# A change to a kernel

A Trainium2 kernel in Tile. Each change is traced through the code before it is run; then its result is given, and at the end why.

## The inputs

From the reference program:

~~~python
kernel_name = 'mk_sandwich_d1_jaxref_r8_52352d'
_drawn_inputs = setup_inputs
def setup_inputs(seed: int=0):
    np.random.seed(seed)
    _w = jnp.asarray
    def _L0_attn_setup():
        import jax, jax.numpy as jnp
        import numpy as np
        import math
        B, T, E = (2, 256, 256)
        G, QPG, D = (4, 4, 128)
        def sinusoidal_pe(t, d, dtype):
            pos = jnp.arange(t, dtype=jnp.float32)[:, None]
            i = jnp.arange(0, d, 2, dtype=jnp.float32)
            inv_freq = jnp.exp(-(jnp.log(10000.0) * i / d))
            ang = pos * inv_freq
            pe = jnp.zeros((t, d), dtype=jnp.float32)
            pe = pe.at[:, 0::2].set(jnp.sin(ang)).at[:, 1::2].set(jnp.cos(ang))
            return pe.astype(dtype)
        key = jax.random.key(seed)
        ks = jax.random.split(key, 6)
        s = lambda fan_in: 1.0 / math.sqrt(fan_in)
        return {'x': jax.random.normal(ks[0], (B, T, E), dtype=jnp.float32), 'wq': jax.random.uniform(ks[1], (E, G * QPG * D), jnp.float32, -s(E), s(E)), 'bq': jax.random.uniform(ks[2], (G * QPG * D,), jnp.float32, -s(E), s(E)), 'wkv': jax.random.uniform(ks[3], (E, 2 * G * D), jnp.float32, -s(E), s(E)), 'bkv': jax.random.uniform(ks[4], (2 * G * D,), jnp.float32, -s(E), s(E)), 'wo': jax.random.uniform(ks[5], (G * QPG * D, E), jnp.float32, -s(G * QPG * D), s(G * QPG * D))}
    _L0_attn_in = _L0_attn_setup()
    def _L0_ffn_setup():
        import jax, jax.numpy as jnp
        import numpy as np
        H = 256
        F = 176
        E = 64
        TOP_K = 6
        CAP = 64
        SCALE = 1.0
        F_SH = 2 * F
        B, S = (1, 256)
        key = jax.random.key(seed)
        ks = jax.random.split(key, 8)
        s = 0.02
        return {'hidden_states': jax.random.normal(ks[0], (B, S, H), jnp.float32), 'gate_w': jax.random.normal(ks[1], (E, H), jnp.float32) * s, 'w_gate': jax.random.normal(ks[2], (E, H, F), jnp.float32) * s, 'w_up': jax.random.normal(ks[3], (E, H, F), jnp.float32) * s, 'w_down': jax.random.normal(ks[4], (E, F, H), jnp.float32) * s, 'sh_gate': jax.random.normal(ks[5], (F_SH, H), jnp.float32) * s, 'sh_up': jax.random.normal(ks[6], (F_SH, H), jnp.float32) * s, 'sh_down': jax.random.normal(ks[7], (H, F_SH), jnp.float32) * s}
    _L0_ffn_in = _L0_ffn_setup()
    _d = {'L0_attn_x': _L0_attn_in['x'], 'L0_attn_wq': _L0_attn_in['wq'], 'L0_attn_bq': _L0_attn_in['bq'], 'L0_attn_wkv': _L0_attn_in['wkv'], 'L0_attn_bkv': _L0_attn_in['bkv'], 'L0_attn_wo': _L0_attn_in['wo'], 'L0_ffn_gate_w': _L0_ffn_in['gate_w'], 'L0_ffn_w_gate': _L0_ffn_in['w_gate'], 'L0_ffn_w_up': _L0_ffn_in['w_up'], 'L0_ffn_w_down': _L0_ffn_in['w_down'], 'L0_ffn_sh_gate': _L0_ffn_in['sh_gate'], 'L0_ffn_sh_up': _L0_ffn_in['sh_up'], 'L0_ffn_sh_down': _L0_ffn_in['sh_down']}
    _x0 = _d['L0_attn_x']
    _d['L0_attn_x'] = jax.random.normal(jax.random.fold_in(jax.random.key(seed), 1), (8, 512, 256), dtype=_x0.dtype)
    del _x0
    return _d
def setup_inputs(seed=0):
    import zlib
    import numpy as np
    out = dict(_drawn_inputs(seed))
    spreads = {}
    factors = {'L0_attn_bq': 2.822,
     'L0_ffn_gate_w': 3.506,
     'L0_ffn_w_gate': 2.861,
     'L0_ffn_w_up': 2.748,
     'L0_ffn_w_down': 2.758}
    for name, (base, spread) in spreads.items():
        noise = np.random.default_rng([zlib.crc32(name.encode()), seed]).standard_normal(out[name].shape)
        drawn = base * np.exp(spread * noise) if base else spread * noise
        out[name] = jnp.asarray(drawn.astype(out[name].dtype))
    for name, factor in factors.items():
        out[name] = (out[name] * factor).astype(out[name].dtype)
    return out
~~~

## The kernel

This version passes the check below. Parts that the changes do not touch are left out, as marked.

~~~python
import itertools
import math
from contextlib import ExitStack
import concourse.bass as bass
import concourse.tile as tile
from concourse import mybir
from concourse._compat import with_exitstack
from concourse.bass import ds, ts
from concourse.masks import make_identity
F32 = mybir.dt.float32
U32 = mybir.dt.uint32
I32 = mybir.dt.int32
# ... lines 13 to 16 left out
P = 128
B, T, E = 8, 512, 256
NT = B * T
NI = T // P
BS = 32
HALF = P // 2
NB = 5
NC = E // P
G, QPG, D = 4, 4, 128
NH = G * QPG
NX, F, TOPK, CAP = 64, 176, 6, 64
FC = F // 2
NM = NX // 2
FSH = 2 * F
SH_CHUNKS = [(0, 128), (128, 128), (256, 96)]
EPS = 1e-5
NEG = -3.0e38
BIG = 3.0e38
ROW = E + NX
WARM = 14
EARLY = 5
ET_ROWS = EARLY * T
# ... lines 39 to 44 stand in the diff
    nc = tc.nc
    PSUM = bass.MemoryType.PSUM
    const = ctx.enter_context(tc.tile_pool(name="const", bufs=1))
    dram = ctx.enter_context(tc.tile_pool(name="dram", bufs=1, space=bass.MemoryType.DRAM))
    small = ctx.enter_context(tc.tile_pool(name="small", bufs=4))
    ps_s = ctx.enter_context(tc.tile_pool(name="ps_s", bufs=3, space=PSUM))
    ps_m = ctx.enter_context(tc.tile_pool(name="ps_m", bufs=3, space=PSUM))
    ps_o = ctx.enter_context(tc.tile_pool(name="ps_o", bufs=1, space=PSUM))
    ex_d = [dram.tile([P, QPG, NB * HALF], F32, tag=f"ex{n}_d", name=f"ex{n}_d") for n in range(2)]
    exr_d = [dram.tile([P, NI, NC * NI * BS], F32, tag=f"exr{n}_d", name=f"exr{n}_d") for n in range(2)]
    x1_d = dram.tile([NT, E], F32, tag="x1_d", name="x1_d")
    xg_d = dram.tile([ET_ROWS + 1, ROW], F32, tag="xg_d", name="xg_d")
# ... lines 57 to 62 stand in the diff
    make_identity(nc, ident)
    mhalf = const.tile([P, NI], F32, tag="mhalf", name="mhalf")
    nc.gpsimd.memset(mhalf, -0.5)
    mhalf_abs = const.tile([P, NI], F32, tag="mhalf_abs", name="mhalf_abs")
    nc.gpsimd.memset(mhalf_abs, 0.5)
    def norm_scales(tiles, name, order=range(NI)):
        n = len(tiles)
        st = small.tile([P, n, 6], F32, tag="st", name=f"st_{name}")
        for i in order:
            nc.vector.bn_stats(st[:, i, :], tiles[i])
# ... lines 73 to 90 left out
    def rows_of(d, first):
        return d[first : first + T, :].rearrange("(i p) e -> p i e", p=P)
    def normalize(dst, src, mv, rs, i):
        nc.vector.tensor_scalar(dst, src, mv[:, i, 0:1], rs[:, i : i + 1], ALU.subtract, ALU.mult)
    def on_act(dst, src):
        nc.scalar.copy(dst, src)
    def on_dve(dst, src):
        nc.vector.tensor_copy(dst, src)
    def transpose_rows(dst, rows, name):
        for c in range(NC):
            pt = ps_s.tile([P, T], F32, tag="s", name=f"pt_{name}_{c}")
            for i in range(NI):
                nc.tensor.transpose(pt[:, ts(i, P)], rows[:, i, ts(c, P)], ident)
            (on_act, on_dve)[c](dst[:, c, :], pt)
    readings, next_rows = [], []
    def exchange_rows(dst, rows, blocks, ex):
# ... lines 107 to 109 left out
        for a in range(NI):
            nc.sync.dma_start(out=ex[:, a, :].rearrange("(k s) f -> s k f", s=BS),
                              in_=blocks[ts(a, BS)].rearrange("s k c i t -> s k (c i t)"))
        readings.append(lambda: nc.sync.dma_start(out=dst().rearrange("p a c i t -> p (a c i t)"),
                                                  in_=ex.rearrange("p a f -> p (a f)")))
    def in_order(xt, c):
        return xt[:, c, :] if len(xt.shape) == 3 else xt[:, :, c, :, :].rearrange("p a i t -> p i a t")
    def as_taken(out, xt):
        return out if len(xt.shape) == 3 else out.rearrange("p (i a t) -> p i a t", i=NI, a=NI)
    with ExitStack() as part:
        def pool(name, bufs):
            return part.enter_context(tc.tile_pool(name=name, bufs=bufs))
        wpool = pool("weights", 1)
        p1 = pool("p1", 1)
        p2 = pool("p2", 2)
# ... lines 125 to 128 left out
        def load(ap, shape, name):
            t = wpool.tile(shape, F32, tag=name, name=name)
            nc.sync.dma_start(out=t, in_=ap)
            return t
        def load_x(b):
            t = p2.tile([P, NI, E], F32, tag="x", name=f"x_{b}")
            rows = x[ts(b, T), :].rearrange("(i p) e -> p i e", p=P)
# ... lines 136 to 144 left out
            nc.tensor.matmul(warm[:, :P], lhsT=ident, rhs=ident, start=True, stop=True)
        wkv_sb = wpool.tile([P, NC, G, 2, D], F32, tag="wkv_sb", name="wkv_sb")
        for c in range(NC):
            (nc.sync, nc.scalar)[c].dma_start(out=wkv_sb[:, c], in_=wkv[ts(c, P), :].rearrange("p (g k d) -> p g k d", g=G, k=2))
        wq_first = wpool.tile([P, NC, QPG * D], F32, tag="wq_sb0", name="wq_sb0")
        nc.scalar.dma_start(out=wq_first, in_=wq[:, : QPG * D].rearrange("(c p) n -> p c n", p=P))
        bk_sb = load(bk_t, [D, G], "bk_sb")
        bq_sb = load(bq_t, [D, NH], "bq_sb")
        pe_sb = load(pe_t, [D, T], "pe_sb")
# ... lines 154 to 160 stand in the diff
            nc.sync.dma_start(out=t[:, :, FSH:],
                              in_=gate_wt.rearrange("(c p) n -> p c n", p=P)[:, :, ts(half, NX // 2)])
        sd_sb = wpool.tile([P, len(SH_CHUNKS), E], F32, tag="sd_sb", name="sd_sb")
        for n, (f0, fw) in enumerate(SH_CHUNKS):
            nc.sync.dma_start(out=sd_sb[:fw, n, :], in_=sh_down_t[ds(f0, fw), :])
        mask = wpool.tile([P, T], F32, tag="mask", name="mask")
        nc.gpsimd.memset(mask, 0.0)
        for h in range(QPG):
            square = mask[ts(h, BS), T - BS :]
            nc.gpsimd.affine_select(out=square, in_=square, pattern=[[-1, BS]], compare_op=ALU.is_ge,
                                    fill=NEG, base=0, channel_multiplier=1)
        weighed = [wpool.tile([P, NB + 1, NI, 2, BS], F32, tag=f"e{at}", name=f"e{at}") for at in range(2)]
        identb = wpool.tile([P, P], BF16, tag="identb", name="identb")
        nc.vector.tensor_copy(identb, ident)
        sorting = p3.tile([P, 2 * (CAP + T // 2) + T // 2], F32, tag="wgu_late", name="sorting", bufs=1)
        keyrow = sorting[:, 2 * (CAP + T // 2) :]
        offs = wpool.tile([P, 1], F32, tag="offs", name="offs")
        own = wpool.tile([P, 1], F32, tag="own", name="own")
        ones = wpool.tile([P, P], BF16, tag="ones", name="ones")
        upto = wpool.tile([P, P], BF16, tag="upto", name="upto")
        places = wpool.tile([P, CAP], F32, tag="places", name="places")
        turn = wpool.tile([1, NM], F32, tag="turn", name="turn")
        def constants():
            for half in range(2):
                nc.gpsimd.iota(keyrow[ts(half, NX), :], pattern=[[-1, T // 2]], base=NT - half * (T // 2),
                               channel_multiplier=0, allow_small_or_imprecise_dtypes=True)
            for odd in range(2):
                nc.gpsimd.memset(offs[ts(odd, CAP), :], float(NT + odd * (ET_ROWS + CAP)))
                nc.gpsimd.iota(own[ts(odd, CAP), :], pattern=[[0, 1]], base=0, channel_multiplier=1,
# ... lines 190 to 200 left out
        def zeros():
            zero = p1.tile([P, ROW], F32, tag="hid", name="zero")
# ... lines 203 to 205 left out
            yield
            for r in range(ET_ROWS + CAP, 2 * (ET_ROWS + CAP), P):
                n = min(P, 2 * (ET_ROWS + CAP) - r)
                nc.sync.dma_start(out=y_d[r : r + n, :], in_=zero[:n, :E])
                yield
        NK = B * NH
        seqs = {}
        live = {}
        po = {}
        def prepare(b):
            s = seqs[b] = {"kt": {}, "v": {}}
# ... lines 217 to 220 left out
            def normal():
                mv, rs = s.pop("scales")
                s["xn"] = p1.tile([P, NI, E], F32, tag="xn", name=f"xn_{b}")
                for i in range(NI):
                    normalize(s["xn"][:, i, :], s["x"][:, i, :], mv, rs, i)
            def turn():
                if 0 < b <= EARLY + 1:
                    blocks = p1.tile([P, NI, NC, NI, BS], F32, tag="y", name=f"xb_a{b}")
                    def rows():
                        s["rows"] = p1.tile([P, NI, NC, NI, BS], F32, tag="y", name=f"xr_a{b}")
                        return s["rows"]
                    exchange_rows(rows, s["xn"], blocks, exr_d[0])
                    return
                s["xnt"] = p2.tile([P, NC, T], F32, tag="xnt", name=f"xnt_{b}")
                transpose_rows(s["xnt"], s["xn"], f"a{b}")
            def sort():
                s["xnt"] = p2.tile([P, NC, T], F32, tag="xnt", name=f"xnt_{b}")
                for c in range(NC):
                    nc.gpsimd.tensor_copy(as_taken(s["xnt"][:, c, :], s["rows"]), in_order(s["rows"], c))
            yield rows
            yield scales
            yield normal
            yield turn
            if 0 < b <= EARLY + 1:
                yield sort
        def keys(b, g):
            s = seqs[b]
            pk = bank([P, T], f"pk_{b}_{g}")
            for c in range(NC):
                nc.tensor.matmul(pk, lhsT=wkv_sb[:, c, g, 0, :], rhs=s["xnt"][:, c, :], start=c == 0, stop=c == NC - 1)
            kt = s["kt"][g] = p2.tile([D, T], F32, tag="kt", name=f"kt_{b}_{g}")
            nc.vector.scalar_tensor_tensor(kt, pk, bk_sb[:, g : g + 1], pe_sb, ALU.add, ALU.add)
        def values(b, g, n):
            s = seqs[b]
# ... lines 255 to 262 left out
        def group_step(k):
            b, n = divmod(k, NH)
            g, step = n // QPG + 1, n % QPG
# ... lines 266 to 279 left out
        def queries(k):
            half, pair = divmod(k, 2)
# ... lines 282 to 307 left out
        def sides_of(t, c):
            tiles = t[:, c, :].rearrange("p (u v) -> p u v", v=P)
# ... lines 310 to 322 left out
        def product(out, factor, first=False, last=False):
            nc.tensor.matmul(out, lhsT=factor[0], rhs=factor[1], start=first, stop=last, skip_group_check=True)
        def ask(k):
            group, pair = k // QPG + 1, k % QPG // 2
# ... lines 327 to 346 left out
            tiles = pe_sb.rearrange("d (u v) -> d u v", v=P)
# ... lines 348 to 368 left out
        def ask_fourth(k):
            l = asked[k]
            product(l["back"][:, 1], l["f"][4], last=True)
        def answer_fourth(k):
            l = asked.pop(k)
            total(l, 1, 0, l["back"][:, 1])
        by_rows = {}
        def rows_at(k):
            flat = p2.tile([P, NB * 2 * P], F32, tag="rows", name=f"by_rows_{k}")
            nc.gpsimd.memset(flat, 0.0)
            by_rows[k], first = [], 0
            for n, _ in units_of(k)[3]:
                w = key_blocks(n) * P
                by_rows[k].append(flat[:, first : first + 2 * w].rearrange("p (r c t) -> p r c t", r=2, t=BS))
                first += 2 * w
# ... lines 384 to 387 left out
        def blocks_of(k, q):
# ... lines 389 to 391 left out
            first = NI * (end - key_blocks(row // 2))
            return weighed[k % 2].rearrange("p j a r t -> p (j a) r t")[:, first : first + row + 1, r, :]
        def scores(k, q):
            b, g, m, _ = units_of(k)
# ... lines 396 to 401 left out
            psc = ps_s.tile([P, T], F32, tag="s", name=f"psc_{k}_{q}")
            nc.tensor.matmul(psc[:, :w], lhsT=halves[k // 2][:, at, :, :].rearrange("d h t -> d (h t)"),
                             rhs=seqs[b]["kt"][g][:, :w], start=True, stop=True)
            e = blocks_of(k, q)
            nc.vector.tensor_tensor_reduce(
                out=e, in0=psc[:, :w].rearrange("p (c t) -> p c t", t=BS),
                in1=mask[:, T - w :].rearrange("p (c t) -> p c t", t=BS), scale=-1.0 / math.sqrt(D), scalar=BIG,
# ... lines 409 to 419 left out
        def placed(k):
            first = 0
            for n, end in units_of(k)[3]:
                count = key_blocks(n)
                yield n, end, first, count
                first += count
        def turned(k):
            eb = p2.tile([P, NI, NB, 2, BS], F32, tag="eb", name=f"eb_{k}")
            for _, end, first, count in placed(k):
                nc.vector.transpose(eb[:, :, first : first + count, :, :].rearrange("p a j r t -> p j a r t"),
                                    weighed[k % 2][:, end - count : end, :, :, :])
            ex = ex_d[k % 2]
            for h in range(QPG):
                nc.sync.dma_start(out=ex[:, h, :].rearrange("(a s) f -> s a f", s=BS),
                                  in_=eb[ts(h, BS)].rearrange("s a j r t -> s a (j r t)"))
            while readings:
                readings.pop()()
            l = live[k]
            l["et"] = p2.tile([P, QPG, NB, HALF], F32, tag="et", name=f"et_{k}")
            nc.sync.dma_start(out=l["et"].rearrange("s h j f -> s (h j f)"), in_=ex.rearrange("p h f -> p (h f)"))
            while next_rows:
                next_rows.pop()()
        def turned_at_once(k, evictions=(on_act, on_dve) * 2):
            l = live[k]
            et = l["et"] = p2.tile([P, QPG, NB, HALF], F32, tag="et", name=f"et_{k}")
            rows = et.rearrange("p h j (r t) -> p (j r) h t", t=BS)
            terms = [by_rows[k][u][:, r, ts(j, NI), :].rearrange("p c t -> p (c t)")
                     for u, (_, _, _, count) in enumerate(placed(k)) for j in range(count) for r in range(2)]
            for n in range(0, len(terms), NI):
                some = terms[n : n + NI]
                pt = ps_s.tile([P, NI, QPG, BS], F32, tag="s", name=f"pe_{k}_{n}")
                for at, e in enumerate(some):
                    nc.tensor.transpose(pt[:, at, :, :].rearrange("p h t -> p (h t)"), e, ident)
                evictions[n // NI](rows[:, n : n + len(some), :, :], pt[:, : len(some), :, :])
        def mix(k):
            b, g, m, _ = units_of(k)
            et = live.pop(k)["et"]
            pav = [bank([P, QPG, 2, HALF], f"pav_{k}")] * 2
            if k == NK - 1:
                pav[1] = bank([P, QPG, 2, HALF], f"pav_{k}_1")
            for n, _, first, count in placed(k):
                for j in range(count):
# ... lines 462 to 472 stand in the diff
                    nc.scalar.activation(ao, pav[n // NI][:, :, n % 2, :], AF.Identity, bias=bias)
        results = {}
        def tiles_at(j):
            return (1, 2) if j % 2 else (0, 3)
        def project(j, i):
# ... lines 478 to 498 stand in the diff
        def best(dst, src):
            for r in range(0, CAP, 8):
                nc.vector.max(dst[:, r : r + 8], src)
                if r + 8 < CAP:
                    nc.vector.match_replace(out=src, in_to_replace=dst[:, r : r + 8], in_values=src,
                                            imm_value=0.0)
                yield
        def route(b, xg, l):
            lg = l.pop("lg")
            pg = bank([P, NI, NX], f"pg_{b}")
            for i in range(NI):
                nc.tensor.transpose(pg[:, i, :], lg[:, ts(i, P)], ident[:NX, :NX])
            most = small.tile([P, NI], F32, tag="most", name=f"most_{b}")
            nc.vector.tensor_reduce(most, pg, AX.X, ALU.max, negate=True)
            sc = p1.tile([P, NI, NX], F32, tag="sc", name=f"sc_{b}")
# ... lines 514 to 517 left out
            yield
# ... lines 519 to 521 left out
            left = p1.tile([P, NI, NX], F32, tag="sc", name=f"left_{b}")
# ... lines 523 to 526 left out
            yield
# ... lines 528 to 531 left out
            chosen = p1.tile([P, NI, NX], BF16, tag="chosen", name=f"chosen_{b}")
            nc.vector.tensor_scalar(chosen, left, 0.0, None, ALU.is_lt)
            if b >= EARLY:
                yield
                pp = bank([P, NI + 1, NX], f"pp_{b}")
                for i in range(NI + 1):
                    terms = [(ones, j) for j in range(i)] + [(upto, i)] * (i < NI)
                    for n, (w, j) in enumerate(terms):
# ... lines 540 to 542 left out
                at = table["places"] = p1.tile([P, NI, NX], F32, tag="sc", name=f"places_{b}")
                nc.vector.tensor_add(at, pp[:, :NI, :], base.unsqueeze(1).to_broadcast([P, NI, NX]))
                nc.vector.tensor_mul(at, at, chosen)
                if b + 1 < B:
                    table["base"] = p1.tile([P, NX], F32, tag="base", name=f"base_{b + 1}", bufs=2)
# ... lines 548 to 550 left out
                yield
                return
            nc.sync.dma_start(out=rows_of(xg_d, b * T), in_=xg[:, :, :ROW])
            yield
            pc = bank([P, 2, P], f"pc_{b}")
            for j in range(NI):
                nc.tensor.matmul(pc[ts(j // 2, NX), j % 2, :], lhsT=chosen[:, j, :], rhs=identb,
# ... lines 558 to 562 left out
            nc.vector.scalar_tensor_tensor(now[:, CAP:], keyrow, float(-b * T), pc.rearrange("p j t -> p (j t)"),
                                           ALU.add, ALU.mult)
            keyed[0] = keys_at(b + 1)
            yield
            yield from best(keyed[0][:, :CAP], now)
        def tables():
            room = p2.tile([P, T], F32, tag="gt", name="tables", bufs=1)
# ... lines 570 to 575 left out
            first = room[:NX, 2 * CAP : 3 * CAP]
            yield
            for n, _ in enumerate(best(first, both)):
                if n % 2:
                    yield
            pk = bank([P, NM], "pslot")
            cols = ident[:NX, :NX].rearrange("p (m k) -> p k m", k=2)
            for odd in range(2):
                nc.tensor.matmul(pk[ts(odd, CAP), :], lhsT=first, rhs=cols[:, odd, :], start=True, stop=True)
# ... lines 585 to 589 left out
            idx = p1.tile([P, NM, 2], U32, tag="idx", name="idx")
# ... lines 591 to 593 left out
        def free_slots():
            first, both = table["first"], table["room"][:NX, : 2 * CAP]
# ... lines 596 to 697 left out
        def marks(m, scores, places_, name, pool, tag):
            at = small.tile([P, 2, NI, 2], F32, tag="at", name=f"at_{name}")
# ... lines 700 to 702 left out
            shape = [P, NI, 2, CAP]
# ... lines 704 to 716 left out
        def turn_scores(marked, name, pool, tag, bufs=None):
# ... lines 718 to 723 left out
        def experts():
# ... lines 725 to 727 left out
            for m in range(NM + 5):
# ... lines 729 to 740 left out
                if m >= 2:
                    next(later, None)
                if m == NM + 4:
                    pairs["all"] = True
                yield
        def output(b, y, x1):
# ... lines 747 to 750 left out
            yield
# ... lines 752 to 755 left out
            yield
            nc.sync.dma_start(out=rows_of(out, b * T), in_=x1)
            yield
        def finish(b, tags):
            ys = [q.tile([P, NI, E], F32, tag=tag, name=f"y{n}_{b}") for n, (q, tag) in enumerate(tags[:2])]
            for k in range(2):
                nc.scalar.dma_start(out=ys[k], in_=rows_of(y_d, k * (ET_ROWS + CAP) + b * T))
                yield
# ... lines 764 to 766 left out
            yield
            yield from output(b, ys[0], x1)
# ... lines 769 to 772 left out
        def shared(b, xt2, l, tags="mmmmmm"):
            hid = p1.tile([P, len(SH_CHUNKS), T], F32, tag="hid", name=f"hid_{b}")
            tags, todo = iter(tags), {}
            def part(py, n, tiles=range(NI)):
                fw = SH_CHUNKS[n][1]
                for i in tiles:
                    nc.tensor.matmul(py[i // 2][:, i % 2, :], lhsT=hid[:fw, n, ts(i, P)], rhs=sd_sb[:fw, n, :],
                                     start=n == 2 and i % 2 == 0, stop=False, skip_group_check=True)
            def late(py):
                l["y"] = p1.tile([P, NI, E], F32, tag="y", name=f"y_{b}")
                for i in range(NI):
                    nc.tensor.matmul(py[i // 2][:, i % 2, :], lhsT=l["gt"][:, ts(i, P)], rhs=l["dd"], start=False,
                                     stop=True, skip_group_check=True)
                    if i % 2:
                        on_act(l["y"][:, i - 1 : i + 1, :], py[i // 2])
                nc.sync.dma_start(out=rows_of(ly_d, b * T - ET_ROWS), in_=l["y"])
            l |= {"late": late, "part": part, "hidden": lambda n: todo.pop(n)()}
            for n, (f0, fw) in reversed(list(enumerate(SH_CHUNKS))):
                mw = min(P, fw + NX // 2)
                pgu = []
                for w_sb, name in ((sg_sb, "psg"), (su_sb, "psu")):
                    tag = next(tags)
                    pp = (bank([P, T], f"{name}_{b}_{n}") if tag == "m" else
                          ps_s.tile([P, T], F32, tag=tag, name=f"{name}_{b}_{n}"))
                    for c in range(NC):
                        nc.tensor.matmul(as_taken(pp[:mw, :], xt2), lhsT=w_sb[:, c, ds(f0, mw)], rhs=in_order(xt2, c),
                                         start=c == 0, stop=c == NC - 1)
                    pgu.append(pp)
                gs = (p2.tile([P, T], F32, tag="qt", name=f"gs_{b}_{n}") if b == B - 2 and n == 0 else
                      p2.tile([P, T], F32, tag="gs", name=f"gs_{b}_{n}", bufs=1))
                if b < B - 1:
                    nc.scalar.activation(gs[:fw, :], pgu[0][:fw, :], AF.Tanh, scale=0.5)
                if fw < P:
                    l["lg"] = p1.tile([NX, T], F32, tag="y", name=f"lg_{b}")
                    on_act(l["lg"][: NX // 2, :], pgu[0][fw:, :])
                    on_act(l["lg"][NX // 2 :, :], pgu[1][fw:, :])
                if b == B - 1:
# ... lines 810 to 814 left out
                yield
                if b != B - 2 or n == 2:
                    todo.pop(n)()
                    yield
            if b >= B - 2:
                return
            def products(i, py, first, last):
                for n, (f0, fw) in enumerate(SH_CHUNKS):
                    nc.tensor.matmul(py, lhsT=hid[:fw, n, ts(i, P)], rhs=sd_sb[:fw, n, :], start=first and n == 0,
                                     stop=last and n == len(SH_CHUNKS) - 1, skip_group_check=True)
            y = l["y"] = p1.tile([P, NI, E], F32, tag="y", name=f"y_{b}")
            for n in range(2):
                py = bank([P, 2, E], f"py_{b}_{n}")
                for k in range(2):
                    i = 2 * n + k
                    products(i, py[:, k, :], k == 0, b < EARLY)
                    if b >= EARLY:
                        nc.tensor.matmul(py[:, k, :], lhsT=l["gt"][:, ts(i, P)], rhs=l["dd"], start=False, stop=True,
                                         skip_group_check=True)
                on_act(y[:, ts(n, 2), :], py)
            yield
# ... lines 836 to 844 stand in the diff
            def scales(src, name):
                l["scales"] = norm_scales(tiles_of(src), f"{name}{b}")
            def residual_sums():
                mv, rs = l.pop("scales")
                shift = shifts(mv, rs, f"o{b}") if b < EARLY else None
                for i in range(NI):
                    if b < EARLY:
                        scale_on_act(l["o"][:, i, :], l["o"][:, i, :], rs, shift, i)
                    else:
                        normalize(l["o"][:, i, :], l["o"][:, i, :], mv, rs, i)
                for i in range(NI):
                    nc.gpsimd.tensor_add(xt[:, i, :], xt[:, i, :], l["o"][:, i, :])
            def store():
                (nc.scalar if b < EARLY else nc.sync).dma_start(out=rows_of(x1_d, b * T), in_=xt)
            def rows():
                mv, rs = l.pop("scales")
                l["xg"] = p1.tile([P, NI, ROW], F32, tag="xg", name=f"xg_{b}")
                shift = shifts(mv, rs, f"f{b}") if b < EARLY else None
                for i in range(NI):
                    if b < EARLY and i % 2:
                        scale_on_act(l["xg"][:, i, :E], xt[:, i, :], rs, shift, i)
                    else:
                        normalize(l["xg"][:, i, :E], xt[:, i, :], mv, rs, i)
            def turn():
                if b < EARLY - 1:
                    l["xt2"] = p1.tile([P, NI, NC, NI, BS], F32, tag="xt2", name=f"xt2_{b}")
                    blocks = p1.tile([P, NI, NC, NI, BS], F32, tag="xn", name=f"xb_f{b}")
                    exchange_rows(lambda: l["xt2"], l["xg"], blocks, exr_d[1])
                    return
                l["xt2"] = p1.tile([P, NC, T], F32, tag="xt2", name=f"xt2_{b}")
                transpose_rows(l["xt2"], l["xg"], f"f{b}")
            def gate():
                l["r"] = route(b, l["xg"], l)
                next(l["r"])
            def shared_gate():
                l["f"] = shared(b, l["xt2"], l, "mmmmss" if b == B - 2 else "msmsms")
                next(l["f"])
            def go(which, n=1):
                return lambda: [next(l[which]) for _ in range(n)]
            steps = {
                "2D": copies, "3M": lambda: scales(l["o"], "o"), "4A": residual_sums,
                "5M": lambda: scales(xt, "f"), "5B": store, "6A": rows,
                "6M": turn, "7A": shared_gate, "7B": go("f"), "8A": gate,
                "8D": go("r"), "9D": go("r"),
            }
            def choice_behind(steps):
                choose, then = steps.pop("8D"), steps.get("9A", lambda: None)
                return steps | {"9A": lambda: (choose(), then())}
            if b == B - 2:
                steps["6D"] = steps.pop("6M")
            if b < B - 2:
                steps |= {"9A": go("f"), "9B": go("f"), "11A": go("f"), "11B": go("f")}
            if b < EARLY:
                steps |= {"10A": go("r"), "10D": go("r", 2),
                          "11D": go("r", 2), "12A": go("f"), "12D": go("r", 2), "13A": go("f"), "13D": go("r", 2)}
                steps["7M"], steps["7D"] = steps.pop("7A"), steps.pop("7B")
                if b == EARLY - 1:
                    steps["6D"] = steps.pop("6M")
                    return choice_behind(steps)
                steps = choice_behind(steps)
                return {
                    f"{int(at[:-1]) + (int(at[:-1]) > 6)}{at[-1]}": step for at, step in steps.items()}
            def mark():
                l["marks"] = marks(table["m"], l["xg"][:, :, E:ROW], table["places"], b, p1, "y")
            def gather_rows():
                gather("late", [(l["xg"], l["marks"][0])])
                l["gt"] = turn_scores(l.pop("marks")[1], b, *((p1, "xn") if b == EARLY else (p2, "gt", 1)))
            def begin_output():
                x1 = residual(b, p1, "xn") if b == EARLY else xt
                l["out"] = output(b, l["y"], x1)
                next(l["out"])
# ... lines 916 to 918 left out
            steps = choice_behind(steps) | {
                "10A": go("r"), "10B": mark, "10D": gather_rows, "11D": lambda: gate_up("late"),
                "12A": lambda: gate_up_hidden("late"), "12D": lambda: turn_hidden("late"), "13A": down_late,
            }
            if b < B - 2:
                return steps | {"13B": go("f"), "13D": lambda: [next(l["f"]), begin_output()],
                                "14B": go("out"), "15A": go("out")}
            steps["l"] = l
            steps["shared"], steps["output"] = go("f"), lambda: next(l["out"]) if "out" in l else begin_output()
            return steps
        def last_part(before):
            b, xt, sums = B - 1, seqs[B - 1]["x"], po.pop(B - 1)
# ... lines 931 to 933 left out
            mv, rs = norm_scales([sums[i // 2][:, i % 2, :] for i in range(NI)], f"o{b}", (3, 2, 0, 1))
            next(other["f"])
            xt2 = p2.tile([P, NC, T], F32, tag="rows", name=f"xt2_{b}")
# ... lines 937 to 943 left out
            other["part"](py6, 2)
# ... lines 945 to 947 left out
            xg = p1.tile([P, NI, ROW], F32, tag="xg", name=f"xg_{b}")
            for i in range(NI):
                if i % 2:
                    scale_on_act(xg[:, i, :E], xt[:, i, :], rs, fshift, i)
                else:
                    normalize(xg[:, i, :E], xt[:, i, :], mv, rs, i)
            other["hidden"](1)
            transpose_rows(xt2, xg, f"f{b}")
            for i in range(NI):
                nc.gpsimd.tensor_scalar(xt[:, i, :], xt[:, i, :], shift[:, i : i + 1], 1.0, ALU.add, ALU.mult)
            other["part"](py6, 0)
            f = shared(b, xt2, l, "msmsms")
            next(f)
            other["part"](py6, 1)
            r = route(b, xg, l)
            next(r)
            other["late"](py6)
            next(r)
            next(r)
            next(f)
            next(f)
            next(r)
            marked = marks(table["m"], xg[:, :, E:ROW], table["places"], b, p2, "xnt")
            next(f)
            next(f)
            gather("late", [(xg, marked[0])])
            gt = turn_scores(marked[1], b, p2, "kt")
            gate_up("late")
            output6()
            py = l["py"] = [ps_o.tile([P, 2, E], F32, tag=f"o{n}", name=f"py_{b}_{n}") for n in range(2)]
            l["part"](py, 2)
            l["part"](py, 1)
            gate_up_hidden("late")
            next(f)
            output6()
            turn_hidden("late")
            l["part"](py, 0, (0, 1))
            output6()
            down("late")
            l["part"](py, 0, (2, 3))
            for i in range(NI):
                nc.tensor.matmul(py[i // 2][:, i % 2, :], lhsT=gt[:, ts(i, P)], rhs=pairs["late"]["dd"],
                                 start=False, stop=True, skip_group_check=True)
            return py, xt
        def last_output(py, x1):
            b = B - 1
# ... lines 994 to 1007 left out
            y = p2.tile([P, NI, E], F32, tag="xnt", name=f"y_{b}")
# ... lines 1009 to 1020 left out
        def finish_early():
            rows = [finish(b, EARLY_TAGS + [[(p1, "xn"), (p2, "xnt")][b % 2]]) for b in range(EARLY)]
            def at(n, mixed):
                for b, first in reversed(list(enumerate(FINISHED_AT))):
                    if first <= n <= first + 3 if mixed else n in (first, first + 2):
                        next(rows[b])
            return at
        units = list(prepare(0))
        assert len(units) == 4
        for u in units[:2]:
            u()
        constants()
        for u in units[2:]:
            u()
        keys(0, 0)
        queries(0)
# ... lines 1037 to 1043 stand in the diff
        def side(s, place):
            behind.pop(f"{s}{place}", lambda: None)()
        for k in range(NK):
            b, s = divmod(k, NH)
            active = k >= EARLY * NH + 14
            if k == NK - 5:
                rows_at(NK - 2)
                rows_at(NK - 1)
            scores(k, 3)
            scores(k, 2)
# ... lines 1054 to 1059 stand in the diff
                next(routed, None)
            scores(k, 1)
            scores(k, 0)
            if in_pairs(k - 1):
                answer(k - 1)
            if in_pairs(k - 2):
                answer_fourth(k - 2)
            quiet = in_pairs(k) and not (b and s in ((10, 12) if b < EARLY else (12,)))
            if quiet:
                projections(k)
                ask(k)
            if k == NK - 1:
                projections(k)
                turned_at_once(k - 1, (on_dve,) * NI)
# ... lines 1074 to 1079 stand in the diff
            if k < NK - 1 and not quiet:
                projections(k)
            side(s, "B")
            asked_for = {2: (4, 5), 3: (6,), 4: (7,)}.get(k, (k + 2,) if JOINED_TO * QPG <= k + 2 < NK else ())
            if active and s == 3:
                for q in asked_for:
                    queries(q)
                asked_for = ()
            if active and not finishing:
                next(routed, None)
            if s == 9 and b <= EARLY + 1:
                next(ahead)()
            for q in asked_for:
                queries(q)
            if in_pairs(k):
                if not quiet:
                    ask(k)
                ask_sum(k)
            if in_pairs(k - 1):
                ask_rest(k - 1)
            if finishing:
                finish_at(k - finishing, True)
            side(s, "M")
# ... lines 1103 to 1108 stand in the diff
                ask_fourth(k - 1)
            if b <= EARLY and s == 8:
                next(ahead)()
            if active and not finishing:
                next(routed, None)
            for _ in range((0, 0, 1, 1, 1, 1, 0, 0, 0, 0, 0, 0, 2, 2, 2, 2, 2, 2, 2, 2, 2, 1, 1)[k] if k < NH + 7 else 0):
                next(zeroing, None)
            if k in (1, 4, 7, 10):
                join_heads({1: 2, 4: 3, 7: 0, 10: 1}[k])
            if k == 2 or s == 11 and b < EARLY:
                join_rows(b + 1 if s == 11 else 0)
            if k == FIRST_FREE:
                work = table["work"]
                table["rest"] = nc.values_load(work[0:1, 0:1], min_val=0, max_val=NM - 1)
                table["m"] = nc.values_load(work[0:1, 1:2], (ET.DVE, ET.SP), min_val=0, max_val=NM - 1)
                pairs["late"] = {"m": table["m"], "wgu_at": {"tag": "wgu_late", "bufs": 1},
                                 "wd_at": {"tag": "wd_late", "bufs": 1}}
                load_gate_up("late")
            if k == FIRST_FREE + 2:
# ... lines 1128 to 1133 stand in the diff
            if s in ((6, 8, 9) if b == EARLY + 1 else (10,) if b <= EARLY else ()):
                next(ahead)()
            if k not in (2, 3):
                group_step(k)
            twice = active and k > EARLY * NH + NH
            if twice and not finishing:
                next(routed, None)
            if finishing:
                finish_at(k - finishing, False)
# ... lines 1143 to 1145 left out
        for i in tiles_at(NK // 2 - 2):
            project(NK // 2 - 2, i)
        turned_at_once(NK - 1)
        mix(NK - 1)
        for i in reversed(tiles_at(NK // 2 - 1)):
            project(NK // 2 - 1, i)
        sums, *last = last_part(behind)
        order.close()
        with tc.For_i(0, table["rest"], 1) as n:
# ... lines 1155 to 1159 left out
            for b in range(EARLY, B):
                q, tag = [(p1, "hid"), (wpool, "e0"), (wpool, "e1")][b - EARLY]
                xg = q.tile([P, NI, LROW], F32, tag=tag, name=f"rest_xg_{b}")
                nc.sync.dma_start(out=xg, in_=rows_of(lxg_d, b * T - ET_ROWS))
                q, tag = [(p1, "y"), (p2, "x"), (p1, "xt2")][b - EARLY]
                mark, marked = marks(m, xg[:, :, E:ROW], xg[:, :, ROW:], f"rest_{b}", q, tag)
                parts.append((xg, mark))
                gts.append(turn_scores(marked, f"rest_{b}", p2, *(("kt",) if b > EARLY else ("gt", 1))))
# ... lines 1168 to 1172 left out
            for i in range(NI):
                nc.tensor.matmul(sums[i // 2][:, i % 2, :], lhsT=gts[-1][:, ts(i, P)], rhs=pairs["late"]["dd"],
                                 start=False, stop=True, skip_group_check=True)
            for b in range(EARLY, B - 1):
                y = p2.tile([P, NI, E], F32, tag="xnt", name=f"rest_y_{b}")
                nc.sync.dma_start(out=y, in_=rows_of(ly_d, b * T - ET_ROWS))
                for i in range(NI):
                    py = bank([P, E], f"rest_py_{b}_{i}")
                    nc.tensor.matmul(py, lhsT=gts[b - EARLY][:, ts(i, P)], rhs=pairs["late"]["dd"], start=True, stop=True)
                    nc.vector.tensor_add(y[:, i, :], y[:, i, :], py)
                nc.sync.dma_start(out=rows_of(ly_d, b * T - ET_ROWS), in_=y)
                for _ in output(b, y, residual(b, p1, "xn")):
                    pass
        with tc.manual_schedule(engines={ET.PE, ET.DVE, ET.Activation, ET.Pool, ET.SP}):
            last_output(sums, *last)
def _positions():
    import numpy as np
    f = np.float32
    inv = np.exp(-(np.log(f(10000.0)) * np.arange(0, D, 2, dtype=f) / f(D))).astype(f)
    ang = np.arange(T, dtype=f)[:, None] * inv
    pe = np.zeros((T, D), f)
    pe[:, 0::2], pe[:, 1::2] = np.sin(ang), np.cos(ang)
    return pe.T
def kernel(**inputs):
# ... lines 1197 to 1200 left out
    bkv = a["L0_attn_bkv"].reshape(G, 2, D)
    ins = {
        "x": a["L0_attn_x"].reshape(NT, E),
        "wq": a["L0_attn_wq"],
        "bq_t": a["L0_attn_bq"].reshape(NH, D).T,
        "wkv": a["L0_attn_wkv"],
        "bk_t": bkv[:, 0].T,
        "bv": bkv[:, 1].reshape(G * D),
        "wo": a["L0_attn_wo"],
# ... lines 1210 to 1220 left out
    for name, v in ins.items():
        v = np.ascontiguousarray(v)
        arrays[f"in_{name}"] = v
        args.append(nc.dram_tensor(f"in_{name}", v.shape, mybir.dt.from_np(v.dtype), kind="ExternalInput").ap())
# ... lines 1225 to 1229 left out
~~~

## The check

Each version is built for the chip and then run in the instruction-level simulator with its race detector on. The run must end, and the outputs must be finite and agree with the reference within bounds. A version can fail by a data race, a semaphore race, a deadlock, NaN or inf, wrong values, a read of memory that it has not written, or a refusal by the build. The simulator fills memory that was never written with NaN and refuses most reads of bytes that still belong to an earlier tile. Tile gives a tile its slot at its first write; tiles of one tag take their slots in the order in which the code first writes them, while other ready work may be reordered; a deadlock over slots is found when the kernel is built.

## Change 1, to the kernel above

~~~diff
--- before.py
+++ after.py
@@ -39,6 +39,7 @@
 LROW = ROW + NX
 TH = T // 2
 JOINED_FROM, JOINED_TO = 2, (EARLY + 1) * G
+CROSSED = range(1, B - 1)
 @with_exitstack
 def sandwich_kernel(ctx, tc, x, wq, bq_t, wkv, bk_t, bv, wo, gate_wt, w_gate, w_up, w_down,
                     sh_gate_t, sh_up_t, sh_down_t, pe_t, out):
@@ -57,6 +58,8 @@
     y_d = dram.tile([2 * (ET_ROWS + CAP), E], F32, tag="y_d", name="y_d")
     lxg_d = dram.tile([NT - ET_ROWS, LROW], F32, tag="lxg_d", name="lxg_d")
     ly_d = dram.tile([NT - ET_ROWS, E], F32, tag="ly_d", name="ly_d")
+    ws_d = [dram.tile([P, 3, 2, P], F32, tag=f"ws{g}_d", name=f"ws{g}_d") for g in range(G)]
+    wc_d = [dram.tile([P, 4, 2, P], F32, tag=f"wc{g}_d", name=f"wc{g}_d") for g in range(G)]
     def bank(shape, name):
         return ps_m.tile(shape, F32, tag="m", name=name)
     ident = const.tile([P, P], F32, tag="ident", name="ident")
@@ -154,7 +157,12 @@
         bv_sb = load(bv.rearrange("(g d) -> d g", d=D), [D, G], "bv_sb")
         wq_sb = [wq_first] + [load(wq[:, ts(g, QPG * D)].rearrange("(c p) n -> p c n", p=P), [P, NC, QPG * D],
                                    f"wq_sb{g}") for g in range(1, G)]
-        wo_sb = load(wo.rearrange("(h d) e -> d h e", d=D), [D, NH, E], "wo_sb")
+        whole = {}
+        def load_whole(n):
+            t = whole[n] = wpool.tile([D, QPG, E], F32, tag="wc", name=f"wo_{n}")
+            nc.scalar.dma_start(out=t, in_=wo.rearrange("(h d) e -> d h e", d=D)[:, ts(n % G, QPG), :])
+        load_whole(0)
+        partial = wpool.tile([P, 2, 7, P], F32, tag="partial", name="partial")
         sg_sb, su_sb = [wpool.tile([P, NC, FSH + NX // 2], F32, tag=name, name=name) for name in ("sg_sb", "su_sb")]
         for half, (t, w) in enumerate(((sg_sb, sh_gate_t), (su_sb, sh_up_t))):
             nc.sync.dma_start(out=t[:, :, :FSH], in_=w.rearrange("(c p) n -> p c n", p=P))
@@ -462,11 +470,11 @@
                     nc.tensor.matmul(pav[n // NI][:, :, n % 2, :], lhsT=seqs[b]["v"][g][:, j, :], rhs=et[:, :, first + j, :],
                                      start=j == 0, stop=j == count - 1, skip_group_check=True)
             if k % 2 == 0:
-                results[k // 2] = {i: p2.tile([D, QPG, P], F32, tag="ao", name=f"ao_{k}_{i}", bufs=3)
-                                   for i in tiles_at(k // 2)}
+                tag = "ac" if b == B - 1 and k % 4 else "ao"
+                results[k // 2] = p2.tile([D, 2, QPG, P], F32, tag=tag, name=f"ao_{k}", bufs=1)
             bias = bv_sb[:, g : g + 1]
             for n, _, _, _ in placed(k):
-                ao = results[k // 2][n // 2][:, :, ts(n % 2, HALF)]
+                ao = results[k // 2][:, tiles_at(k // 2).index(n // 2), :, ts(n % 2, HALF)]
                 if k == NK - 1 and n < NI:
                     nc.vector.tensor_scalar_add(ao, pav[n // NI][:, :, n % 2, :], bias)
                 else:
@@ -478,21 +486,113 @@
             b, n = divmod(j, 2 * G)
             if n == 0 and i == 0:
                 po[b] = [ps_o.tile([P, 2, E], F32, tag=f"o{n}", name=f"po_{b}_{n}") for n in range(2)]
-            ao = results[j].pop(i)
+            ao = results[j][:, tiles_at(j).index(i)]
             for h in range(QPG):
-                nc.tensor.matmul(po[b][i // 2][:, i % 2, :], lhsT=ao[:, h, :], rhs=wo_sb[:, n // 2 * QPG + h, :],
+                nc.tensor.matmul(po[b][i // 2][:, i % 2, :], lhsT=ao[:, h, :], rhs=whole[j // 2][:, h, :],
                                  start=n == 0 and h == 0, stop=n // 2 == G - 1 and h == QPG - 1, skip_group_check=True)
-        def projections(k):
+        crossed, outs, sets = {}, {}, {}
+        def blocks_of_whole(t):
+            return t.rearrange("d (n k) (u e) -> d k u n e", k=2, u=2)
+        def make_sets(g):
+            w = blocks_of_whole(whole[g])
+            t = p1.tile([P, 4, 2, P], F32, tag="xt2", name=f"sets_{g}")
+            nc.gpsimd.tensor_sub(t[:, 0], w[:, 0, 1], w[:, 0, 0])
+            nc.gpsimd.tensor_sub(t[:, 1], w[:, 1, 1], t[:, 0])
+            yield
+            nc.gpsimd.tensor_sub(t[:, 2], w[:, 1, 1], w[:, 0, 1])
+            nc.gpsimd.tensor_sub(t[:, 3], w[:, 1, 0], t[:, 1])
+            yield
+            for k in range(2):
+                nc.scalar.dma_start(out=ws_d[g][:, k], in_=w[:, k, 0])
+            nc.scalar.dma_start(out=wc_d[g][:, 0], in_=w[:, 1, 1])
+            yield
+            nc.scalar.dma_start(out=wc_d[g][:, 1:], in_=t[:, :3])
+            nc.scalar.dma_start(out=ws_d[g][:, 2], in_=t[:, 3])
+            yield
+        def load_set(n, d, name):
+            t = wpool.tile(list(d[0].shape), F32, tag=name, name=f"{name}_{n}")
+            nc.scalar.dma_start(out=t.rearrange("p k n e -> p (k n e)"), in_=d[n % G].rearrange("p k n e -> p (k n e)"))
+            sets.setdefault(n, {})[name] = t
+        def sides_of_results(j):
+            (x11, x12), (x21, x22) = [[results[j][:, u].rearrange("d (n k) q -> d k n q", k=2)[:, k] for k in range(2)]
+                                      for u in range(2)]
+            return x11, x12, x21, x22
+        def cross(j):
+            x11, x12, x21, x22 = sides_of_results(j)
+            t = crossed[j] = p2.tile([D, 4, 2, P], F32, tag="ac", name=f"crossed_{j}", bufs=1)
+            nc.gpsimd.tensor_add(t[:, 1], x21, x22)
+            nc.gpsimd.tensor_sub(t[:, 2], t[:, 1], x11)
+            nc.gpsimd.tensor_sub(t[:, 3], x11, x21)
+            nc.gpsimd.tensor_sub(t[:, 0], x12, t[:, 2])
+        def multiply(j, factors, name, tag):
+            bank_ = ps_o.tile([P, len(factors[0]), P], F32, tag=tag, name=f"{name}_{j}")
+            for pair in range(2):
+                for n, (a, w) in enumerate(factors[pair]):
+                    nc.tensor.matmul(bank_[:, n, :], lhsT=a, rhs=w, start=pair == 0 and n == 0,
+                                     stop=pair == 1 and n == len(factors[0]) - 1, skip_group_check=True)
+            return bank_
+        def straight(j):
+            x11, x12, _, x22 = sides_of_results(j)
+            w = sets[j // 2]["ws"]
+            po[j, 0] = multiply(j, [[(x[:, n], w[:, k, n]) for k, x in enumerate((x11, x12, x22))] for n in range(2)],
+                                "ps", "o0")
+        def across(j):
+            w, t = sets[j // 2]["wc"], crossed.pop(j)
+            po[j, 1] = multiply(j, [[(t[:, k, n], w[:, k, n]) for k in range(4)] for n in range(2)], "pc", "o1")
+        def add_up(j, part):
+            b, n = divmod(j, 2 * G)
+            sums, bank_ = partial[:, n % 2, (0, 3)[part] : (3, 7)[part], :], po.pop((j, part))
+            if n < 2:
+                on_act(sums, bank_)
+            else:
+                nc.vector.tensor_add(sums, bank_, sums)
+        def combine(b, odd):
+            t = partial[:, odd]
+            if not odd:
+                outs[b] = p1.tile([P, NI, E], F32, tag="xn", name=f"o_{b}")
+            first, second = [outs[b][:, i, :].rearrange("p (u e) -> p u e", u=2) for i in tiles_at(odd)]
+            nc.gpsimd.tensor_add(first[:, 0], t[:, 0], t[:, 1])
+            nc.gpsimd.tensor_add(t[:, 5], t[:, 0], t[:, 5])
+            nc.gpsimd.tensor_add(t[:, 6], t[:, 5], t[:, 6])
+            nc.gpsimd.tensor_add(t[:, 3], t[:, 4], t[:, 3])
+            nc.gpsimd.tensor_add(second, t[:, 2:5:2], t[:, 6:7].to_broadcast([P, 2, P]))
+            nc.gpsimd.tensor_add(first[:, 1], t[:, 5], t[:, 3])
+        def projected(k):
             j, odd = divmod(k, 2)
             j -= 2
+            b, n = divmod(j, 2 * G)
+            return j, odd, b, n, n == 2 * G - 1
+        def projections(k):
+            j, odd, b, n, last = projected(k)
             if j < 0:
                 return
-            if j % (2 * G) == 2 * G - 1:
-                tiles = () if odd else tiles_at(j)
-            else:
-                tiles = tiles_at(j)[odd : odd + 1]
-            for i in tiles:
-                project(j, i)
+            if b not in CROSSED:
+                for i in () if odd else tiles_at(j):
+                    project(j, i)
+            elif not odd:
+                straight(j)
+            elif not last:
+                across(j)
+        def projections_before(k):
+            j, odd, b, n, last = projected(k)
+            if b in CROSSED and not odd:
+                cross(j)
+        def projections_behind(k):
+            j, odd, b, n, last = projected(k)
+            if b in CROSSED:
+                if not odd:
+                    add_up(j, 0)
+                elif not last:
+                    add_up(j, 1)
+                if last and not odd:
+                    across(j)
+        def projections_end(k):
+            j, odd, b, n, last = projected(k)
+            if b in CROSSED:
+                if last and not odd:
+                    add_up(j, 1)
+                if n == 2 * G - 2 and odd:
+                    combine(b, 0)
         keyed = [None]
         def keys_at(b):
             return sorting[:, ts(b % 2, CAP + T // 2)]
@@ -836,9 +936,13 @@
             nc.sync.dma_start(out=rows_of(y_d, b * T) if b < EARLY else rows_of(ly_d, b * T - ET_ROWS), in_=y)
             yield
         def feed_forward(b):
-            xt, sums = seqs[b]["x"], po.pop(b)
+            xt, sums = seqs[b]["x"], po.pop(b, None)
             l = {}
             def copies():
+                if b in CROSSED:
+                    combine(b, 1)
+                    l["o"] = outs.pop(b)
+                    return
                 l["o"] = p1.tile([P, NI, E], F32, tag="xn", name=f"o_{b}")
                 for n in range(2):
                     nc.scalar.copy(l["o"][:, ts(n, 2), :], sums[n])
@@ -1037,7 +1141,13 @@
         queries(1)
         values(0, 0, 0)
         values(0, 0, 1)
-        behind, ahead = {}, iter(())
+        behind, ahead, making = {}, iter(()), iter(())
+        def load_sets(k):
+            n, step = divmod(k, NI)
+            if step == 3 and (n // G) in CROSSED:
+                load_set(n, ws_d, "ws")
+            if step == 0 and n and (n - 1) // G in CROSSED:
+                load_set(n - 1, wc_d, "wc")
         routed, zeroing = experts(), zeros()
         twice, finishing = False, 0
         FIRST_FREE = (EARLY + 1) * NH + 6
@@ -1054,6 +1164,7 @@
             if s == 6 and b <= EARLY:
                 ahead = prepare(b + 1)
                 next_rows.append(next(ahead))
+            projections_before(k)
             if 0 <= k - 1 < NK - 2:
                 turned(k - 1)
             if twice and not finishing:
@@ -1074,6 +1185,7 @@
             if k < 2:
                 queries(k + 2)
             weigh(k)
+            load_sets(k)
             if b <= EARLY and s == 7:
                 next(ahead)()
             side(s, "A")
@@ -1103,6 +1215,7 @@
             if k == 2:
                 group_step(2)
                 group_step(3)
+            projections_behind(k)
             if k >= 2:
                 mix(k - 2)
             if in_pairs(k - 1):
@@ -1128,6 +1241,12 @@
                 load_down("late")
             if s == 2 and b:
                 behind = feed_forward(b - 1)
+            projections_end(k)
+            if k % NI == 2 and k // NI and k // NH not in CROSSED:
+                load_whole(k // NI)
+            if k % NI == 0 and 1 <= k // NI <= G:
+                making = make_sets(k // NI - 1)
+            next(making, None)
             side(s, "D")
             if s == 6 and b == EARLY + 1:
                 ahead = prepare(b + 1)
~~~

### Trace

1. The hunks, in order.
 - `CROSSED = range(1, B - 1)`, that is batches 1 to 6.
 - DRAM tiles `ws_d` and `wc_d`, four each.
 - `wo_sb` goes. `load_whole(n)` fills one group of `wo` under tag "wc" of `wpool` (bufs 1) on the Activation queue. `partial` is added.
 - `results[j]` becomes one tile, tag "ao" or "ac", bufs 1.
 - New: `make_sets`, `load_set`, `cross`, `straight`, `across`, `add_up`, `combine` and the `projections_*` helpers, on tags "xt2", "ac", "ws", "wc", "xn" and PSUM o0 and o1.
 - `copies` takes `outs[b]`.
 - The main loop calls the helpers, `load_whole` and `next(making, None)`.

2. Space. Removed: `wo_sb` 16·256·4 = 16384 bytes and "ao" 3·4·128·4 = 6144, together 22528. Added: "wc" 4096, "partial" 2·7·128·4 = 7168, "ws" 3072, "ao" 4096, "ac" 4096, together 22528. The net is zero. "xt2" still needs 1024 floats.

3. Does the algebra hold? Weights: t0 = w12−w11, t1 = w22−t0, t2 = w22−w12, t3 = w21−t1. `ws` holds w11, w21, t3; `wc` holds w22, t0, t1, t2. Activations: S1 = x21+x22, S2 = S1−x11, S3 = x11−x21, S4 = x12−S2, ordered S4, S1, S2, S3. So `partial` holds x11w11, x12w21, x22t3, S4w22, S1t0, S2t1, S3t2. `combine` gives first[0] = p0+p1, U2 = p0+p5, U3 = U2+p6, second = (p2, p4)+U3, and first[1] = U2+p4+p3. That is Winograd's form with the sign of T4 folded into t3, so the values are right.

4. Is the PSUM accumulation right? `multiply` starts only at pair 0, n 0. By the Trainium skill's PSUM page, a `first_mm` clears the whole bank's bits, so the other columns overwrite on pair 0 and add on pair 1. Four 128-float products fill exactly 2 KiB. In the new helpers Pool touches only `partial`, `outs`, weights, `results` and the tiles that `make_sets` and `cross` write, all SBUF; `add_up` reads PSUM on ACT or DVE with one PSUM input. Legal.

5. Are the "ao" slots free in time? `mix(2j+1)` ends `results[j]` at trip 2j+3. Trip 2j+4 runs `cross(j)` and `straight(j)`, then `mix(2j+2)` first-writes `results[j+1]`. For j=8 that is k=20, readers before the writer. For batch 7, k=112 takes "ao" and k=114 takes "ac"; `crossed_55` is read by `across(55)` in trip 114, and the "ac" write comes in trip 116. At the end `results[62]` (ao) and `results[63]` (ac) coexist. This closes.

6. PSUM o0 and o1. `po[0]` is read by `copies` at k=18, and `straight(8)` writes o0 at k=20. For j=15, k=34 runs straight, `add_up(15,0)`, across, then `add_up(15,1)` in `projections_end`, before step "2D" runs `combine(1, 1)`. `combine(1, 0)` ran at k=33 and created `outs[1]`, so the name exists. `partial` is first filled by the n<2 copies at k=20 to 23, before any add.

7. Loading of the sets. "ws" for n=4 loads at k=19, first read by `straight(8)` at k=20. "wc" for n=4 loads at k=20 and is read at k=21. The last, n=27, loads at k=112 and is read at 113 and 114; `load_whole(28)` at k=114 follows that. For batch 7, j=56 reads `whole[28]` at k=116.

8. Batch 0 and the single "wc" slot. Is each `whole[g]` finished before `load_whole(g+1)`? `project` for j=0 and j=1 runs at k=4 and k=6, both before the tail of trip 6, where the code has
 `if k % NI == 2 and k // NI and k // NH not in CROSSED: load_whole(k // NI)`,
 so `load_whole(1)` fires at k=6. Project closes; `make_sets(0)` is the other reader.

9. `making = make_sets(k // NI - 1)` is made at k=4, and `next(making, None)` runs once a trip, after the `load_whole` line. Trip 4: t0, t1. Trip 5: t2, t3. Trip 6: third piece, `nc.scalar.dma_start(out=ws_d[g][:, k], in_=w[:, k, 0])` for two k, and `wc_d[g][:, 0]` from `w[:, 1, 1]`. Here `w` is a view of `whole[0]`, captured at the first `next`. So in trip 6 the code writes `wo_1` into the only "wc" slot and only then reads `wo_0` three times. k=10 and k=14 repeat it for groups 1 and 2; group 3 has no such load, since k=18 lies in batch 1.

10. What does that order do? `wo_1` can take the slot only when `wo_0` is released, and the release depends on all accessors, the three later reads included. Both the load and the reads go through `nc.scalar`. If that queue keeps code order, the load waits for reads queued behind it, which is a cycle. Could the reads be moved ahead as ready work? Only if Activation is left to the scheduler. The printed `order.close()` after the loop, together with `with tc.manual_schedule(engines={ET.PE, ET.DVE, ET.Activation, ET.Pool, ET.SP})` for `last_output`, points to a hand-kept order in the loop also. The lines that open `order` are left out, so which engines it holds is not shown.

11. Remaining places. `make_sets` holds "xt2" until k=19, and `xt2_0` is written after k=22. "xn" taken at s=1 instead of s=2 follows the last reads of the preceding batch's tiles, which the steps place at s=15 or earlier. The DRAM writes of sets (k=6 to 19) precede the reads from k=19 on in code.

12. Forecast: arithmetic, space, PSUM and the steady-state slots hold. The fault met first is the "wc" slot at k=6, where the load of `wo_1` is issued on the Activation queue ahead of the last reads of `wo_0`. With the queue in code order, the build should find a slot deadlock. If Activation may be reordered there, the reads go first and the version would pass.

Verdict before the run: it deadlocks (chance of passing: 32 in 100).

### Result

The version deadlocked.

~~~text
DeadlockException: Deadlock detected!
Tile wo_1_681 (needed by I-682, InstDMACopy from kernel.py::163) is waiting for a slot of tag 'wc' of pool 'weights' (bufs=1); all of that tag's slots are held by wo_0_151.
Tile pv_0_2_1_762 (needed by I-763, InstMatmult from kernel.py::268) is waiting for a slot of tag 'm' of pool 'ps_m' (bufs=3); all of that tag's slots are held by pav_5_746, pq_back_6_655, pv_0_2_0_687.
If the tiles on a line above must be live at the same time, raise bufs= for their tag or give some of them another tag.
  line 1345, in kernel: with tile.TileContext(nc) as tc:
~~~

## Trying a fix

Steps 9 and 10 found it: `wo_1` waits for the "wc" slot held by `wo_0`. The `pv_0_2_1` line is likely fallout from the blocked Activation queue. The third `make_sets` piece must precede `load_whole`; moving the two `making` statements up also mends k=10 and k=14.

~~~diff
--- before.py
+++ after.py
@@ -1243,9 +1243,9 @@
                 behind = feed_forward(b - 1)
             projections_end(k)
-            if k % NI == 2 and k // NI and k // NH not in CROSSED:
-                load_whole(k // NI)
             if k % NI == 0 and 1 <= k // NI <= G:
                 making = make_sets(k // NI - 1)
             next(making, None)
+            if k % NI == 2 and k // NI and k // NH not in CROSSED:
+                load_whole(k // NI)
             side(s, "D")
             if s == 6 and b == EARLY + 1:
~~~

At k=6, 10 and 14 the last reads of the old group now precede its successor's load; the fourth piece reads only `t`. The next set starts two trips after that load. No space or count changes. The deadlock may have hidden a fault in later trips: "xn" is taken one trip earlier while `FINISHED_AT` is left out, and the changed rounding may move routing. The printed slot orders close, so a pass is likelier than not. Chance of passing: 72 in 100.

The patched version passed the check.

The pass confirms that moving the two `making` statements above the load removes the deadlock, and that no later fault shows in this check; the patched version was not run on a chip. It cures the fault: the reads now precede the reload. It gives up no part of the change; `load_whole` only stands later within its trip. The `pv_0_2_1` reading, a guess resting on left-out lines, fits the pass.

## Why change 1 failed

The rule comes from Tile: a tile's slot is released only after all its accessors, so a successor in a one-slot tag cannot be written ahead of a read that stands behind it on the same queue, where that queue keeps code order. Before the change `wo_sb` was loaded once, under its own tag with no successor, so no read could stand behind a reload.

On a chip. The build stops while the instructions are being ordered, so no program exists and nothing reaches a chip.

The trace in hindsight. Steps 8 and 9 decided it and hold. Step 10 left open whether Activation could be reordered, because the lines that open `order` are left out, and took `order.close()` as the hint. The failing run settles that for this place: the reads were not moved ahead of the load.

Step 11's clearance of "xn" leans on printed steps, with `FINISHED_AT` among the left-out lines. The patched version keeps the space, arithmetic, PSUM and remaining slot patterns that steps 2 to 7 closed, and it passes. Step 11's last sentence is too broad: in trip 19 `load_sets(k)` reads `ws_d[0]` before `next(making, None)` issues the last writes. Those go to `wc_d[3]` and `ws_d[3]`, so nothing turns on it.

To carry over. When a resident tile becomes one reloaded into a single-slot tag, list every reader of the old tile, later pieces of a generator included, and check that each can run before the reload. On the reload's own queue, where that queue keeps code order, the reader must stand ahead of the reload; on another queue it must not depend on work that waits behind the reload.
